# A change to a kernel

A Trainium2 kernel in Tile for eight cores. Each change is traced through the code before it is run; then its result is given, and at the end why.

## The inputs

From the reference program:

~~~python
kernel_name = 'mk_decoder_postln_d1_seqx_r8_d5aff5'
~~~

The reference program's inputs, by name, type and shape, before any split over the cores:

~~~text
x: bfloat16 [64, 64, 256]
ctx_2048: bfloat16 [64, 64, 256]
mask_1xSxS2_ff0: bfloat16 [1, 64, 64]
L0_attn_qkv: bfloat16 [256, 768]
L0_attn_o_proj: bfloat16 [256, 256]
L0_attn_gamma: bfloat16 [256]
L0_attn_beta: bfloat16 [256]
L0_xattn_Wq: bfloat16 [256, 2048]
L0_xattn_bq: bfloat16 [2048]
L0_xattn_Wk: bfloat16 [256, 512]
L0_xattn_bk: bfloat16 [512]
L0_xattn_Wv: bfloat16 [256, 512]
L0_xattn_bv: bfloat16 [512]
L0_xattn_Wo: bfloat16 [2048, 256]
L0_xattn_qn_w: bfloat16 [128]
L0_xattn_kn_w: bfloat16 [128]
L0_ffn_gate_w: bfloat16 [64, 256]
L0_ffn_gu_w: bfloat16 [64, 128, 256]
L0_ffn_dp_w: bfloat16 [64, 256, 64]
L0_ffn_sh_gate_w: bfloat16 [64, 256]
L0_ffn_sh_up_w: bfloat16 [64, 256]
L0_ffn_sh_down_w: bfloat16 [256, 64]
L0_ffn_sh_gate1_w: bfloat16 [1, 256]
~~~

## The kernel

This version passes the check below.

~~~python
import math
from contextlib import ExitStack
import concourse.bass as bass
from concourse import mybir
from concourse.kernels.custom_comms.mesh import tile_mesh_allgather_device
F32 = mybir.dt.float32
BF = mybir.dt.bfloat16
I32 = mybir.dt.int32
ALU = mybir.AluOpType
AF = mybir.ActivationFunctionType
AX = mybir.AxisListType
GROUPS = [list(range(8))]
SH = ("core_a", "core_b", "hbm")
NT = 4
def input_shard_spec():
    return {
        "x": (SH, None, None),
        "ctx_2048": (SH, None, None),
        "L0_ffn_gu_w": (None, SH, None),
        "L0_ffn_dp_w": (None, SH, None),
    }
def interleave(*gens):
    gens = list(gens)
    while gens:
        for g in list(gens):
            if next(g, "end") == "end":
                gens.remove(g)
def lock(*gens, skew=0):
    live = dict(enumerate(gens))
    step = 0
    while live:
        w = 0
        for t in list(live):
            if step >= t * skew:
                r = next(live[t], "end")
                if r == "end":
                    del live[t]
                else:
                    w += r or 0
        step += 1
        yield w
def chain(*gens):
    for g in gens:
        yield from g
def run(main, *fillers):
    for _ in main:
        for g, n in fillers:
            for _ in range(n):
                next(g, None)
def kernel(tc, ins, outs):
    nc = tc.nc
    out = outs[0]
    V, S, G, T = nc.vector, nc.scalar, nc.gpsimd, nc.tensor
    with ExitStack() as st:
        sb = st.enter_context(tc.sbuf_pool(name="const", bufs=1))
        wk = st.enter_context(tc.sbuf_pool(name="work", bufs=2))
        w4 = st.enter_context(tc.sbuf_pool(name="work4", bufs=4))
        w1 = st.enter_context(tc.sbuf_pool(name="work1", bufs=1))
        wb = st.enter_context(tc.sbuf_pool(name="big", bufs=6))
        wa = st.enter_context(tc.sbuf_pool(name="big2", bufs=2))
        wm = st.enter_context(tc.sbuf_pool(name="mid", bufs=5))
        psT = st.enter_context(tc.psum_pool(name="psT", bufs=1))
        psA = st.enter_context(tc.psum_pool(name="psA", bufs=3))
        psG = st.enter_context(tc.psum_pool(name="psG", bufs=3))
        psO = st.enter_context(tc.psum_pool(name="psO", bufs=1))
        S.preload_act_table_set("natural_log_exp_and_others")
        tpb = psT.tile([128, 2, 512], BF, name="tpb")
        tpn = [0]
        def tp_tile(shape):
            tpn[0] += 1
            n = math.prod(shape[1:])
            ap = tpb[0:shape[0], tpn[0] % 2, 0:n]
            return ap.rearrange("p (a b) -> p a b", a=shape[1]) if len(shape) == 3 else ap
        def load(name, shape, src, eng=None, dt=BF):
            t = sb.tile(shape, dt, name=name)
            (eng or nc.sync).dma_start(out=t[:], in_=src)
            return t
        xf = ins["x"].rearrange("b s h -> (b s) h")
        x_sb = load("x_sb", [128, NT, 256], xf.rearrange("(t p) h -> p t h", p=128))
        rows = sb.tile([6, 128], BF, name="rows")
        S.dma_start(out=rows[0:2, :], in_=ins["L0_attn_gamma"].rearrange("(k p) -> k p", p=128))
        S.dma_start(out=rows[2:4, :], in_=ins["L0_attn_beta"].rearrange("(k p) -> k p", p=128))
        qkv = load("qkv", [128, 2, 768], ins["L0_attn_qkv"].rearrange("(k p) n -> p k n", p=128))
        ctx = load("ctx", [128, NT, 256], ins["ctx_2048"].rearrange("b s h -> (b s) h").rearrange("(t p) h -> p t h", p=128))
        rows2 = sb.tile([4, 128], BF, name="rows2")
        S.dma_start(out=rows2[0:1, :], in_=ins["L0_xattn_qn_w"][:].unsqueeze(0))
        S.dma_start(out=rows2[1:2, :], in_=ins["L0_xattn_kn_w"][:].unsqueeze(0))
        S.dma_start(out=rows2[2:4, :], in_=ins["L0_ffn_sh_gate1_w"].rearrange("o (k p) -> (o k) p", p=128))
        Wk = load("Wk", [128, 2, 512], ins["L0_xattn_Wk"].rearrange("(k p) n -> p k n", p=128))
        brow = sb.tile([128, 3072], BF, name="brow")
        V.memset(brow[:], 0.0)
        G.dma_start(out=brow[0:1, 2048:2560], in_=ins["L0_xattn_bk"][:].unsqueeze(0))
        G.dma_start(out=brow[0:1, 2560:3072], in_=ins["L0_xattn_bv"][:].unsqueeze(0))
        G.dma_start(out=brow[0:1, 0:2048], in_=ins["L0_xattn_bq"][:].unsqueeze(0))
        msk = sb.tile([128, 64], BF, name="msk")
        for i in range(2):
            G.dma_start(out=msk[i * 64:(i + 1) * 64, :], in_=ins["mask_1xSxS2_ff0"][0])
        Wv = load("Wv", [128, 2, 512], ins["L0_xattn_Wv"].rearrange("(k p) n -> p k n", p=128))
        wo1 = load("wo1", [128, 2, 256], ins["L0_attn_o_proj"].rearrange("(k p) n -> p k n", p=128))
        gun = w1.tile([128, 8, 256], BF, name="gun")
        dpn = w1.tile([128, 32, 64], BF, name="dpn")
        gv = ins["L0_ffn_gu_w"].rearrange("e (q j) h -> j e q h", j=2)
        for j in range(2):
            nc.sync.dma_start(out=gun[j * 64:(j + 1) * 64, :, :], in_=gv[j])
        Wq = w1.tile([128, 2, 2048], BF, name="Wq", tag="wqe")
        nc.sync.dma_start(out=Wq[:], in_=ins["L0_xattn_Wq"].rearrange("(k p) n -> p k n", p=128))
        for j in range(2):
            nc.sync.dma_start(out=dpn[j * 64:(j + 1) * 64, :, :], in_=ins["L0_ffn_dp_w"][:, :, :])
        Wo = load("Wo", [128, 16, 256], ins["L0_xattn_Wo"].rearrange("(k p) n -> p k n", p=128))
        gwn = load("gwn", [64, 256], ins["L0_ffn_gate_w"][:, :])
        shn = sb.tile([128, 256], BF, name="shn")
        nc.sync.dma_start(out=shn[0:64, :], in_=ins["L0_ffn_sh_gate_w"][:, :])
        nc.sync.dma_start(out=shn[64:128, :], in_=ins["L0_ffn_sh_up_w"][:, :])
        shd = load("shd", [128, 2, 64], ins["L0_ffn_sh_down_w"].rearrange("(k p) i -> p k i", k=2))
        ident = sb.tile([128, 128], BF, name="ident")
        G.memset(ident[:], 0.0)
        G.affine_select(out=ident[:], in_=ident[:], compare_op=ALU.not_equal, fill=1.0, base=0,
                        pattern=[[-1, 128]], channel_multiplier=1)
        cm = sb.tile([128, 128], F32, name="cm")
        G.memset(cm[:], 0.0)
        G.affine_select(out=cm[:], in_=cm[:], compare_op=ALU.is_ge, fill=-1e30, base=0,
                        pattern=[[-1, 128]], channel_multiplier=1)
        G.affine_select(out=cm[:, 0:64], in_=cm[:, 0:64], compare_op=ALU.is_ge, fill=-1e30, base=63,
                        pattern=[[0, 64]], channel_multiplier=-1)
        ones = sb.tile([128, 1], BF, name="ones")
        V.memset(ones[:], 1.0)
        orow = sb.tile([128, 128], BF, name="orow")
        V.memset(orow[:], 1.0)
        e5 = sb.tile([128, 1], F32, name="e5")
        V.memset(e5[:], 1e-5)
        e6 = sb.tile([128, 1], F32, name="e6")
        V.memset(e6[:], 1e-6)
        mhalf = sb.tile([128, 4], F32, name="mhalf")
        V.memset(mhalf[:], -0.5)
        grp = {"kind": None, "prev": [], "cur": []}
        def act(kind, *a, **kw):
            i = S.activation(*a, **kw).ins
            if kind != grp["kind"]:
                grp["kind"], grp["prev"], grp["cur"] = kind, grp["cur"], []
            grp["cur"].append(i)
            for p in grp["prev"]:
                tc.add_manual_dep(i, p.name, mybir.DependencyInfo(mybir.DependencyClass.NoSync,
                                                                  mybir.DependencyReason.DATA), reason="act table group")
        def rstd_of(dst, var, eps, scale=1.0):
            act("E", dst, var, AF.Ln, bias=eps[:], scale=scale)
            act("E", dst, dst, AF.Exp, scale=-0.5)
        def pow_rstd(x, n, sfx=""):
            rs = w4.tile([128, n], F32, name=f"pw{n}{sfx}")
            G.tensor_tensor(out=rs[:], in0=x, in1=mhalf[:, 0:n], op=ALU.pow)
            return rs
        def ln_stats(y, table=False, sfx=""):
            stt = w4.tile([128, 6], F32, name="bnst" + sfx)
            V.bn_stats(out=stt[:], in_=y)
            mv = w4.tile([128, 2], F32, name="bnmv" + sfx)
            V.bn_aggr(out=mv[:], in_=stt[:])
            if not table:
                V.tensor_scalar(out=mv[:, 1:2], in0=mv[:, 1:2], scalar1=1e-5, scalar2=None, op0=ALU.add)
                return mv, pow_rstd(mv[:, 1:2], 1, sfx)
            rs = w4.tile([128, 1], F32, name="bnrs" + sfx)
            rstd_of(rs[:], mv[:, 1:2], e5)
            return mv, rs
        def ln_apply(eng, dst, y, mv, rs):
            eng.tensor_scalar(out=dst, in0=y, scalar1=mv[:, 0:1], scalar2=rs[:], op0=ALU.subtract, op1=ALU.mult)
        tpp = tp_tile([128, 6])
        T.transpose(tpp[:], rows[:], ident[0:6, 0:6])
        prA = sb.tile([128, 6], F32, name="prA")
        V.tensor_copy(out=prA[:, 0:4], in_=tpp[:, 0:4])
        gam = [prA[:, k:k + 1] for k in range(2)]
        bet = [prA[:, 2 + k:3 + k] for k in range(2)]
        xnT = sb.tile([128, 2, 512], BF, name="xnT")
        x2x = w1.tile([128, NT, 256], BF, name="x2x")
        qk1 = w1.tile([128, 4, 512], BF, name="qk1")
        v1 = sb.tile([128, NT, 256], BF, name="v1")
        def ring(t, kind, shape, dt):
            if t >= 2:
                return psG.tile(shape, dt, name="gu", tag="gu")
            return tp_tile(shape) if kind == "tp" else psA.tile(shape, dt, name=kind, tag=kind)
        def self_pre(t):
            xn = wk.tile([128, 256], BF, name="xn")
            mv, rs = ln_stats(x_sb[:, t, :], t < 2, "f" if t > 1 else "")
            ln_apply(V, xn[:], x_sb[:, t, :], mv, rs)
            G.tensor_tensor(out=x2x[:, t, :], in0=x_sb[:, t, :], in1=x_sb[:, t, :], op=ALU.add)
            yield
            tp = ring(t, "tp", [128, 2, 128], BF)
            for k in range(2):
                T.transpose(tp[:, k, :], xn[:, k * 128:(k + 1) * 128], ident[:])
            for k in range(2):
                V.tensor_scalar(out=xnT[:, k, t * 128:(t + 1) * 128], in0=tp[:, k, :], scalar1=gam[k],
                                scalar2=bet[k], op0=ALU.mult, op1=ALU.add)
            yield
        def self_proj(P):
            cs = slice(P * 256, P * 256 + 256)
            for m in range(2):
                ps = ring(2 * P, "mm", [128, 2, 256], F32)
                for n in range(2):
                    for k in range(2):
                        T.matmul(ps[:, n, :], lhsT=qkv[:, k, (m * 2 + n) * 128:(m * 2 + n + 1) * 128],
                                 rhs=xnT[:, k, cs], start=k == 0, stop=k == 1)
                S.copy(qk1[:, 2 * m:2 * m + 2, cs], ps[:])
            yield
            ps = ring(2 * P, "mm", [128, 2, 256], F32)
            for u in range(2):
                t = P * 2 + u
                for k in range(2):
                    T.matmul(ps[:, u, :], lhsT=xnT[:, k, t * 128:(t + 1) * 128],
                             rhs=qkv[:, k, 512:768], start=k == 0, stop=k == 1)
            S.copy(v1[:, P * 2:P * 2 + 2, :], ps[:])
            yield
        x1f = sb.tile([128, NT, 256], F32, name="x1f")
        x1 = sb.tile([128, NT, 256], BF, name="x1")
        x2 = x1f
        x2T = sb.tile([128, 2, 512], BF, name="x2T")
        WT = sb.tile([128, 512], BF, name="WT")
        sg = sb.tile([128, NT], F32, name="sg")
        def self_tile(t):
            ts = slice(t * 128, (t + 1) * 128)
            sps = ring(t, "mm", [128, 128], F32)
            for k in range(2):
                T.matmul(sps[:], lhsT=qk1[:, k, ts], rhs=qk1[:, 2 + k, ts], start=k == 0, stop=k == 1)
            ssb = wk.tile([128, 128], F32, name="ssb")
            V.scalar_tensor_tensor(out=ssb[:], in0=sps[:], scalar=1.0 / 16, in1=cm[:], op0=ALU.mult, op1=ALU.add)
            mx = w4.tile([128, 1], F32, name="mx1")
            V.tensor_reduce(out=mx[:], in_=ssb[:], axis=AX.X, op=ALU.max, negate=True)
            yield
            p1 = wk.tile([128, 128], BF, name="p1")
            sm = w4.tile([128, 1], F32, name="sm1")
            act("E", p1[:], ssb[:], AF.Exp, bias=mx[:], accum_out=sm[:])
            V.reciprocal(out=sm[:], in_=sm[:])
            tp = ring(t, "tp", [128, 128], BF)
            T.transpose(tp[:], p1[:], ident[:])
            pT = wk.tile([128, 128], BF, name="pT1")
            V.tensor_copy(out=pT[:], in_=tp[:])
            yield
            aps = ring(t, "mm", [128, 2, 128], F32)
            for k in range(2):
                T.matmul(aps[:, k, :], lhsT=v1[:, t, k * 128:(k + 1) * 128], rhs=pT[:], start=True, stop=True)
            aT = wk.tile([128, 2, 128], BF, name="aT1")
            S.copy(aT[:], aps[:])
            yield
            ops = ring(t, "mm", [128, 256], F32)
            for k in range(2):
                T.matmul(ops[:], lhsT=aT[:, k, :], rhs=wo1[:, k, :], start=k == 0, stop=k == 1)
            y = wk.tile([128, 256], F32, name="yf")
            V.scalar_tensor_tensor(out=y[:], in0=ops[:], scalar=sm[:], in1=x2x[:, t, :], op0=ALU.mult, op1=ALU.add)
            mv, rs = ln_stats(y[:], t < 2, "f" if t > 1 else "")
            ln_apply(V, x1[:, t, :], y[:], mv, rs)
            ln_apply(V, x1f[:, t, :], y[:], mv, rs)
            yield
        tpp = tp_tile([128, 4])
        T.transpose(tpp[:], rows2[:], ident[0:4, 0:4])
        prB = sb.tile([128, 4], F32, name="prB")
        V.tensor_copy(out=prB[:], in_=tpp[:])
        wqk = sb.tile([128, 1], F32, name="wqk")
        V.tensor_tensor(out=wqk[:], in0=prB[:, 0:1], in1=prB[:, 1:2], op=ALU.mult)
        guT = sb.tile([128, 8, 2048], BF, name="guT")
        dpT = sb.tile([128, 8, 1024], BF, name="dpT")
        def expert_weights():
            gul = w1.tile([128, 2, 8, 128], BF, name="gul")
            for k in range(2):
                for h in range(2):
                    tp = psO.tile([128, 4, 128], BF, name="mo", tag="mo")
                    for q in range(4):
                        T.transpose(tp[:, q, :], gun[:, h * 4 + q, k * 128:(k + 1) * 128], ident[:])
                    S.copy(gul[:, k, h * 4:h * 4 + 4], tp[:])
                    yield
            tile_mesh_allgather_device(tc, guT[:], gul[:].rearrange("p k q e -> p (k q e)"), "R p f -> S p R f",
                                       replica_groups=GROUPS)
            dpl = w1.tile([128, 32, 32], BF, name="dpl")
            for j in range(2):
                js = slice(j * 64, (j + 1) * 64)
                G.tensor_copy(out=dpl[js], in_=dpn[js].rearrange("p h (q j) -> p j q h", j=2)[:, j])
            tile_mesh_allgather_device(tc, dpT[:], dpl[:].rearrange("p q h -> p (q h)"), "R p f -> S p R f",
                                       replica_groups=GROUPS)
            yield
        guv = guT[:].rearrange("p r (k q e) -> p r k q e", k=2, q=8)
        dpv = dpT[:].rearrange("p r (q h) -> p q r h", q=32)
        ctxT = sb.tile([128, 2, 512], BF, name="ctxT")
        kT = sb.tile([128, 4, 512], BF, name="kT")
        v2 = sb.tile([128, NT, 512], BF, name="v2")
        def kv_tile(t):
            ts = slice(t * 128, (t + 1) * 128)
            tp = psG.tile([128, 2, 128], BF, name="gu", tag="gu")
            for k in range(2):
                T.transpose(tp[:, k, :], ctx[:, t, k * 128:(k + 1) * 128], ident[:])
            V.tensor_copy(out=ctxT[:, :, ts], in_=tp[:])
            yield
            ps = psG.tile([128, 4, 128], F32, name="gu", tag="gu")
            psf = ps[:].rearrange("p k d -> p (k d)")
            T.matmul(psf, lhsT=orow[:], rhs=brow[:, 2048:2560], start=True, stop=False)
            for k in range(2):
                T.matmul(psf, lhsT=ctxT[:, k, ts], rhs=Wk[:, k, :], start=False, stop=k == 1)
            ksq = wk.tile([128, 4, 128], BF, name="ksq")
            S.activation(ksq[:], ps[:], AF.Square)
            kss = w4.tile([128, 4], F32, name="kss")
            V.tensor_reduce(out=kss[:], in_=ksq[:], axis=AX.X, op=ALU.add)
            V.tensor_scalar(out=kss[:], in0=kss[:], scalar1=128e-6, scalar2=None, op0=ALU.add)
            kss = pow_rstd(kss[:], 4)
            kn = wk.tile([128, 4, 128], BF, name="kn")
            V.tensor_tensor(out=kn[:], in0=ps[:], in1=kss[:].unsqueeze(2).to_broadcast([128, 4, 128]), op=ALU.mult)
            yield
            tp = psG.tile([128, 4, 128], BF, name="gu", tag="gu")
            for k in range(4):
                T.transpose(tp[:, k, :], kn[:, k, :], ident[:])
            S.activation(kT[:, :, ts], tp[:], AF.Copy, scale=wqk[:])
            ps = psG.tile([128, 512], F32, name="gu", tag="gu")
            T.matmul(ps[:], lhsT=orow[:], rhs=brow[:, 2560:3072], start=True, stop=False)
            for k in range(2):
                T.matmul(ps[:], lhsT=ctxT[:, k, ts], rhs=Wv[:, k, :], start=False, stop=k == 1)
            S.copy(v2[:, t, :], ps[:])
            yield
        gwT = sb.tile([128, 2, 65], BF, name="gwT")
        shT = sb.tile([128, 2, 128], BF, name="shT")
        sdT = sb.tile([64, 2, 128], BF, name="sdT")
        def small_weights():
            tp = psO.tile([128, 2, 64], BF, name="mo", tag="mo")
            for k in range(2):
                T.transpose(tp[:, k, :], gwn[:, k * 128:(k + 1) * 128], ident[0:64, 0:64])
            V.tensor_copy(out=gwT[:, :, 0:64], in_=tp[:])
            V.tensor_copy(out=gwT[:, :, 64], in_=prB[:, 2:4])
            tp = psO.tile([128, 2, 128], BF, name="mo", tag="mo")
            for k in range(2):
                T.transpose(tp[:, k, :], shn[:, k * 128:(k + 1) * 128], ident[:])
            V.tensor_copy(out=shT[:], in_=tp[:])
            sps = psO.tile([64, 2, 128], BF, name="mo", tag="mo")
            for k in range(2):
                T.transpose(sps[:, k, :], shd[:, k, :], ident[:])
            V.tensor_copy(out=sdT[:], in_=sps[:])
            yield
        def cross_tile(t):
            def early(shape):
                return (psA if t < 2 else psG).tile(shape, F32, name="mm", tag="mm" if t < 2 else "gu")
            tp = tp_tile([128, 2, 128]) if t < 2 else psG.tile([128, 2, 128], BF, name="gu", tag="gu")
            for k in range(2):
                T.transpose(tp[:, k, :], x1[:, t, k * 128:(k + 1) * 128], ident[:])
            x1T = wk.tile([128, 2, 128], BF, name="x1T")
            V.tensor_copy(out=x1T[:], in_=tp[:])
            yield 0.5
            qT = wb.tile([128, 2, 16, 64], BF, name="qT", tag="b")
            sq = wb.tile([128, 2, 16, 64], BF, name="sq", tag="b")
            for g in range(4):
                ps = early([128, 4, 128])
                for h in range(4):
                    hh = slice((g * 4 + h) * 128, (g * 4 + h + 1) * 128)
                    T.matmul(ps[:, h, :], lhsT=brow[:, hh], rhs=orow[:], start=True, stop=False)
                    for k in range(2):
                        T.matmul(ps[:, h, :], lhsT=Wq[:, k, hh], rhs=x1T[:, k, :], start=False, stop=k == 1)
                qs = qT[:, :, g * 4:(g + 1) * 4, :]
                S.copy(qs.rearrange("p b h s -> p h b s"), ps[:].rearrange("p h (b s) -> p h b s", b=2))
                (V if g else G).tensor_tensor(out=sq[:, :, g * 4:(g + 1) * 4, :], in0=qs, in1=qs, op=ALU.mult)
                if g % 2:
                    yield 1.0
            ss = early([128, 8, 2])
            for j in range(8):
                for b in range(2):
                    T.matmul(ss[:, j, b:b + 1], lhsT=sq[:, b, 2 * j:2 * j + 2, :].rearrange("p h s -> p (h s)"),
                             rhs=ones[:], start=True, stop=True)
            rq = w4.tile([128, 16], F32, name="rq")
            rstd_of(rq[:], ss[:].rearrange("p j b -> p (j b)"), e6, 1.0 / 128)
            yield 1.0
            s2 = wb.tile([128, 16, 64], F32, name="s2", tag="b")
            for hf in range(2):
                ps = psA.tile([128, 8, 64], F32, name="mm", tag="mm")
                for jj in range(4):
                    j = hf * 4 + jj
                    for b in range(2):
                        T.matmul(ps[:, jj * 2 + b, :],
                                 lhsT=qT[:, b, 2 * j:2 * j + 2, :].rearrange("p h s -> p (h s)"),
                                 rhs=kT[:, j // 2, t * 128 + b * 64:t * 128 + b * 64 + 64], start=True, stop=True)
                h8 = slice(hf * 8, hf * 8 + 8)
                V.tensor_tensor(out=s2[:, h8, :], in0=ps[:],
                                in1=rq[:, h8].unsqueeze(2).to_broadcast([128, 8, 64]), op=ALU.mult)
                G.tensor_tensor(out=s2[:, h8, :], in0=s2[:, h8, :],
                                in1=msk[:].unsqueeze(1).to_broadcast([128, 8, 64]), op=ALU.add)
                yield 1.0
            mx = w4.tile([128, 16], F32, name="mx2")
            p = wm.tile([128, 16, 64], BF, name="p2", tag="m")
            sm = w4.tile([128, 16], F32, name="sm2")
            pT = wm.tile([128, 8, 128], BF, name="pT2", tag="m")
            for hf in range(2):
                h8 = slice(hf * 8, hf * 8 + 8)
                V.tensor_reduce(out=mx[:, h8], in_=s2[:, h8, :], axis=AX.X, op=ALU.max, negate=t < 2 and hf == 1)
                if t > 1 or hf == 0:
                    V.tensor_tensor(out=s2[:, h8, :], in0=s2[:, h8, :],
                                    in1=mx[:, h8].unsqueeze(2).to_broadcast([128, 8, 64]), op=ALU.subtract)
                yield 1.5
            act("E", p[:, 0:8, :], s2[:, 0:8, :], AF.Exp)
            if t > 1:
                act("E", p[:, 8:16, :], s2[:, 8:16, :], AF.Exp)
            else:
                for i in range(8, 16):
                    act("E", p[:, i, :], s2[:, i, :], AF.Exp, bias=mx[:, i:i + 1])
            yield 0.0
            for hf in range(2):
                h8 = slice(hf * 8, hf * 8 + 8)
                V.tensor_reduce(out=sm[:, h8], in_=p[:, h8, :], axis=AX.X, op=ALU.add)
                V.reciprocal(out=sm[:, h8], in_=sm[:, h8])
                G.tensor_tensor(out=p[:, h8, :], in0=p[:, h8, :],
                                in1=sm[:, h8].unsqueeze(2).to_broadcast([128, 8, 64]), op=ALU.mult)
            yield 1.5
            for hf in range(2):
                tp = tp_tile([128, 4, 128])
                for jj in range(4):
                    j = hf * 4 + jj
                    T.transpose(tp[:, jj, :], p[:, 2 * j:2 * j + 2, :].rearrange("p b e -> p (b e)"), ident[:])
                S.copy(pT[:, hf * 4:hf * 4 + 4, :], tp[:])
            yield 1.0
            aT = wa.tile([128, 16, 128], BF, name="aT2", tag="a")
            for kp in range(2):
                pss = [psA.tile([128, 2, 256], F32, name="mm", tag="mm") for b in range(2)]
                for kk in range(2):
                    kv = kp * 2 + kk
                    for b in range(2):
                        T.matmul(pss[b][:, kk, :], lhsT=v2[b * 64:b * 64 + 64, t, kv * 128:(kv + 1) * 128],
                                 rhs=pT[b * 64:b * 64 + 64, 2 * kv:2 * kv + 2, :].rearrange("p j c -> p (j c)"),
                                 start=True, stop=True)
                for b in range(2):
                    o = aT[:, kp * 8:kp * 8 + 8, b * 64:b * 64 + 64]
                    i = pss[b][:].rearrange("p k (h s) -> p (k h) s", s=64)
                    S.copy(o, i)
            yield 1.0
            ops = psA.tile([128, 256], F32, name="mm", tag="mm")
            for h in range(16):
                T.matmul(ops[:], lhsT=aT[:, h, :], rhs=Wo[:, h, :], start=h == 0, stop=h == 15)
            y = wk.tile([128, 256], F32, name="y")
            V.tensor_tensor(out=y[:], in0=ops[:], in1=x1f[:, t, :], op=ALU.add)
            mv, rs = ln_stats(y[:])
            x2b = wk.tile([128, 256], BF, name="x2b")
            ln_apply(V, x2b[:], y[:], mv, rs)
            ln_apply(V, x2[:, t, :], y[:], mv, rs)
            yield 1.5
            ts = slice(t * 128, (t + 1) * 128)
            tp = tp_tile([128, 2, 128])
            for k in range(2):
                T.transpose(tp[:, k, :], x2b[:, k * 128:(k + 1) * 128], ident[:])
            V.tensor_copy(out=x2T[:, :, ts], in_=tp[:])
            lps = psA.tile([128, 65], F32, name="mm", tag="mm")
            for k in range(2):
                T.matmul(lps[:], lhsT=x2T[:, k, ts], rhs=gwT[:, k, :], start=k == 0, stop=k == 1)
            lg = wk.tile([128, 65], F32, name="lg")
            V.tensor_copy(out=lg[:], in_=lps[:])
            yield 0.5
            m8 = w4.tile([128, 8], F32, name="m8")
            V.max(out=m8[:], in_=lg[:, 0:64])
            zap = wk.tile([128, 64], F32, name="zap")
            V.match_replace(out=zap[:], in_to_replace=m8[:], in_values=lg[:, 0:64], imm_value=-1e30)
            V.tensor_tensor(out=zap[:], in0=zap[:], in1=lg[:, 0:64], op=ALU.not_equal)
            nm = w4.tile([128, 1], F32, name="nm")
            de = wk.tile([128, 64], F32, name="de")
            sgt = sg[:, t:t + 1]
            if t < 2:
                V.tensor_scalar(out=nm[:], in0=m8[:, 0:1], scalar1=-1.0, scalar2=None, op0=ALU.mult)
                act("E", de[:], lg[:, 0:64], AF.Exp, bias=nm[:])
                V.tensor_scalar(out=sgt, in0=lg[:, 64:65], scalar1=-80.0, scalar2=None, op0=ALU.max)
                act("E", sgt, sgt, AF.Exp, scale=-1.0)
                V.tensor_scalar(out=sgt, in0=sgt, scalar1=1.0, scalar2=None, op0=ALU.add)
                V.reciprocal(out=sgt, in_=sgt)
            else:
                V.tensor_scalar(out=nm[:], in0=m8[:, 0:1], scalar1=-0.5, scalar2=None, op0=ALU.mult)
                th = wk.tile([128, 65], F32, name="ee")
                act("S", th[:, 0:64], lg[:, 0:64], AF.Tanh, bias=nm[:], scale=0.5)
                act("S", th[:, 64:65], lg[:, 64:65], AF.Tanh, scale=0.5)
                V.tensor_scalar(out=sgt, in0=th[:, 64:65], scalar1=0.5, scalar2=0.5, op0=ALU.mult, op1=ALU.add)
                V.tensor_scalar(out=de[:], in0=th[:, 0:64], scalar1=-1.0, scalar2=1.0, op0=ALU.mult, op1=ALU.add)
                V.reciprocal(out=de[:], in_=de[:])
                V.scalar_tensor_tensor(out=de[:], in0=th[:, 0:64], scalar=1.0, in1=de[:], op0=ALU.add, op1=ALU.mult)
            V.tensor_tensor(out=de[:], in0=de[:], in1=zap[:], op=ALU.mult)
            s8 = w4.tile([128, 1], F32, name="s8")
            V.tensor_reduce(out=s8[:], in_=de[:], axis=AX.X, op=ALU.add)
            V.reciprocal(out=s8[:], in_=s8[:])
            w = wk.tile([128, 2, 64], BF, name="w")
            V.tensor_scalar(out=w[:], in0=de[:].unsqueeze(1).to_broadcast([128, 2, 64]), scalar1=s8[:],
                            scalar2=None, op0=ALU.mult)
            yield 1.0
            tp = tp_tile([128, 128])
            T.transpose(tp[:], w[:].rearrange("p j e -> p (j e)"), ident[:])
            V.tensor_copy(out=WT[:, ts], in_=tp[:])
            yield 0.5
        outv = out.rearrange("b s h -> (b s) h").rearrange("(r t p) h -> p r t h", r=8, t=NT)
        def moe(t0, nt):
            hs = slice(t0 * 128, (t0 + nt) * 128)
            N = nt * 128
            nq = 2 // nt
            st = {}
            def gu_tile(n, shape=(128, 2, 256)):
                if t0 and n % 5 > 1:
                    return psA.tile(list(shape), F32, name="gu", tag="mm")
                return psG.tile(list(shape), F32, name="gu", tag="gu")
            def shared():
                gus = gu_tile(0, (64, 2, N))
                for g in range(2):
                    for k in range(2):
                        T.matmul(gus[:, g, :], lhsT=shT[:, k, g * 64:(g + 1) * 64], rhs=x2T[:, k, hs],
                                 start=k == 0, stop=k == 1)
                ssl = wk.tile([64, N], BF, name="ssl")
                act("S", ssl[:], gus[:, 0, :], AF.Silu)
                sit = wk.tile([64, N], BF, name="sit")
                V.tensor_tensor(out=sit[:], in0=gus[:, 1, :], in1=ssl[:], op=ALU.mult)
                st["ysh"] = ysh = w1.tile([128, nt, 256], F32, name=f"ysh{t0}")
                ps = gu_tile(1, (128, nt, 256))
                for u in range(nt):
                    T.matmul(ps[:, u, :], lhsT=sit[:, u * 128:(u + 1) * 128], rhs=sdT[:].rearrange("p k h -> p (k h)"),
                             start=True, stop=True)
                for u in range(nt):
                    V.scalar_tensor_tensor(out=ysh[:, u, :], in0=ps[:, u, :], scalar=sg[:, t0 + u:t0 + u + 1],
                                           in1=x2[:, t0 + u, :], op0=ALU.mult, op1=ALU.add)
                yield
            def experts():
                st["ops"] = ops = psO.tile([128, nt, 8, 32], F32, name="mo", tag="mo")
                for n in range(32 // nq):
                    gu = gu_tile(n, (128, 2, nq, N))
                    for j in range(nq):
                        q = n * nq + j
                        for g in range(2):
                            for k in range(2):
                                T.matmul(gu[:, g, j, :], lhsT=guv[:, g * 4 + q // 8, k, q % 8, :], rhs=x2T[:, k, hs],
                                         start=k == 0, stop=k == 1)
                    sl = w4.tile([128, nq, N], BF, name="sl")
                    act("S", sl[:], gu[:, 0], AF.Silu)
                    sw = w4.tile([128, nq, N], BF, name="sw")
                    (V if t0 or n % 4 == 3 else G).tensor_tensor(out=sw[:], in0=sl[:], op=ALU.mult,
                                                            in1=WT[:, hs].unsqueeze(1).to_broadcast([128, nq, N]))
                    it = w4.tile([128, nq, N], BF, name="it")
                    V.tensor_tensor(out=it[:], in0=gu[:, 1], in1=sw[:], op=ALU.mult)
                    for j in range(nq):
                        q = n * nq + j
                        for u in range(nt):
                            T.matmul(ops[:, u], lhsT=it[:, j, u * 128:(u + 1) * 128], rhs=dpv[:, q],
                                     start=q == 0 and u == 0, stop=q == 31, skip_group_check=True)
                    yield
            def end():
                ops, ysh = st["ops"], st["ysh"]
                ob = w1.tile([128, nt, 256], BF, name=f"ob{t0}")
                for u in range(nt):
                    y = wk.tile([128, 256], F32, name="y")
                    V.tensor_tensor(out=y[:], in0=ops[:, u].rearrange("p r h -> p (r h)"), in1=ysh[:, u, :], op=ALU.add)
                    mv, rs = ln_stats(y[:])
                    ln_apply(V, ob[:, u, :], y[:], mv, rs)
                for u in range(nt):
                    every = (wa if t0 < 2 else wb).tile([128, 8, 256], BF, name="every", tag="a" if t0 < 2 else "b")
                    tile_mesh_allgather_device(tc, every[:], ob[:, u, :], "R p f -> S p R f", replica_groups=GROUPS)
                    nc.sync.dma_start(out=outv[:, :, t0 + u, :], in_=every[:])
                yield
            return shared(), experts(), end()
        pairs = [(0, 1), (2, 3)]
        def front(P):
            a, b = pairs[P]
            yield from lock(self_pre(a), self_pre(b))
            yield from self_proj(P)
            yield from lock(self_tile(a), self_tile(b))
        def kvs(P):
            a, b = pairs[P]
            yield from lock(kv_tile(a), kv_tile(b))
        def trace(g, n=None):
            while n is None or n > 0:
                if next(g, "end") == "end":
                    return
                n = n - 1 if n else n
        run(front(0), (kvs(0), 1))
        trace(expert_weights())
        trace(small_weights())
        c0 = lock(cross_tile(0), cross_tile(1), skew=1)
        c1 = lock(cross_tile(2), cross_tile(3), skew=1)
        fill = chain(kvs(1), front(1))
        for _ in range(7):
            next(c0)
            trace(fill, 2)
        trace(fill)
        shA, moA, endA = moe(0, 2)
        shB, moB, endB = moe(2, 1)
        shC, moC, endC = moe(3, 1)
        m0 = chain(shA, moA)
        trace(c0)
        trace(c1, 5)
        for _ in range(3):
            trace(m0, 4)
            trace(c1, 1)
        trace(c1, 2)
        for _ in c1:
            trace(m0, 3)
        trace(m0)
        trace(shB)
        trace(moB, 2)
        trace(endA)
        trace(moB)
        trace(shC)
        trace(moC, 2)
        trace(endB)
        trace(moC)
        trace(endC)
~~~

## The check

Each version is built for the chip and then run in the instruction-level simulator with its race detector on. The run must end, and the outputs must be finite and agree with the reference within bounds. A version can fail by a data race, a semaphore race, a deadlock, NaN or inf, wrong values, a read of memory that it has not written, or a refusal by the build. The simulator fills memory that was never written with NaN and refuses most reads of bytes that still belong to an earlier tile. Tile gives a tile its slot at its first write; tiles of one tag take their slots in the order in which the code first writes them, while other ready work may be reordered; a deadlock over slots is found when the kernel is built.

## Change 1, to the kernel above

~~~diff
--- before.py
+++ after.py
@@ -555,16 +555,15 @@
                 if next(g, "end") == "end":
                     return
                 n = n - 1 if n else n
-        run(front(0), (kvs(0), 1))
-        trace(expert_weights())
-        trace(small_weights())
+        run(front(0), (front(1), 1))
+        fill = chain(kvs(0), kvs(1))
         c0 = lock(cross_tile(0), cross_tile(1), skew=1)
         c1 = lock(cross_tile(2), cross_tile(3), skew=1)
-        fill = chain(kvs(1), front(1))
-        for _ in range(7):
+        for _ in range(6):
             next(c0)
-            trace(fill, 2)
-        trace(fill)
+            trace(fill, 1)
+        late = chain(expert_weights(), small_weights())
+        trace(late)
         shA, moA, endA = moe(0, 2)
         shB, moB, endB = moe(2, 1)
         shC, moC, endC = moe(3, 1)
~~~

### Trace

1. The diff has one hunk, all at the tail of `kernel`, and every change is to tracing order.
   - `run(front(0), (kvs(0), 1))` becomes `run(front(0), (front(1), 1))`. It interleaves self attention of tiles 2, 3 with tiles 0, 1, and touches tags `xn`, `ssb`, `p1`, `pT1`, `aT1`, `yf`, `mm`, `gu`.
   - `fill` changes from `chain(kvs(1), front(1))` to `chain(kvs(0), kvs(1))`. It touches `ctxT`, `kT`, `v2` and tag `gu`.
   - The c0 loop goes from 7 trips with `trace(fill, 2)` to 6 trips with `trace(fill, 1)`.
   - `trace(fill)` is removed.
   - `expert_weights()` and `small_weights()` move after the loop as `late`, fully traced. They touch `gwT`, `shT`, `sdT`, `guT`, `dpT` and tag `mo`.

2. Is `front(1)` fully traced by `run`? `run` advances the filler once per yield of `front(0)`.
   - `lock` yields after every pass, including the pass in which its generators end.
   - `self_pre` has 2 yields, so its lock gives 3. `self_proj` gives 2. `self_tile` has 4 yields, so its lock gives 5. The total is 10.
   - `front(1)` has the same count, and 10 calls of `next(g, None)` reach its tenth yield, which is the empty last pass of the lock.
   - All instructions of tiles 2 and 3 are therefore emitted, so `x1`, `x1f` and `x2x` are written for all four tiles.

3. Can the new interleaving deadlock over slots? `xn` has `bufs=2`.
   - Code order writes xn0, xn1, then xn2, xn3 ahead of the transposes that release xn0.
   - xn2 waits for `T.transpose(tp[:, k, :], xn[...], ident[:])` of tile 0. That needs only xn0, `ident` and a half of `tpb`, and nothing from tile 2.
   - The later tags `ssb`, `p1`, `pT1`, `aT1`, `yf` are each first written in the order 0, 1, 2, 3. ssb2 waits on the Exp of tile 0, which needs p1 slot 0, already ahead of p1 of tile 2.
   - PSUM is split by `if t >= 2: return psG.tile(...)`, so tiles 0, 1 hold `mm` and tiles 2, 3 hold `gu`.
   - For `xn` and these later tags the slot waits point from a later tile to an earlier one, and tiles 0, 1 need nothing from tiles 2, 3, so a cycle is not likely here. `mx1` and `sm1` have four slots for four tiles.

4. Do the `act` groups add an edge that goes the wrong way? All activations in `front` and in the first part of `cross_tile` use kind "E", so `grp["prev"]` stays empty until the first "S". The added dependencies point only at earlier traced instructions. That closes the question for the moved part.

5. Are `gwT` and the expert weights in place before their readers?
   - `cross_tile` segments are: 1 x1T; 2 and 3 the q projection; 4 `ss` and `rq`; 5 and 6 the two halves of `s2`; then 7 and 8 max, 9 Exp, and so on.
   - Six calls of `next(c0)` take tile 0 through segment 6, and tile 1, skewed by one, through segment 5.
   - The read `rhs=gwT[:, k, :]` comes much later, at `lps`, in `trace(c0)`.
   - `late` is traced before `moe(...)` and `trace(c0)`, so `gwT`, `shT`, `sdT`, `guT` and `dpT` precede their readers. `mo` (`bufs=1`) is taken by the weights first and by `experts()` afterwards, in code order.

6. Is `kT` for tiles 0 and 1 traced before it is read? `kvs(0)` is a lock over two `kv_tile` generators with 3 yields each, hence 4 yields.
   - Trip 1: c0 segment 1, then `kvs(0)` piece 1 (`ctxT`).
   - Trip 2: piece 2 (`ksq`, `kn`).
   - Trip 3: piece 3, which runs `S.activation(kT[:, :, ts], ...)` and `S.copy(v2[:, t, :], ps[:])` for t = 0, 1.
   - Trip 4: the empty closing pass.
   - Tile 0 first reads `rhs=kT[:, j // 2, t * 128 + b * 64:...]` in segment 5, on trip 5. The write comes before it, so tiles 0 and 1 are served.

7. What is left of `fill` for tiles 2 and 3?
   - Trip 5: `chain` finds `kvs(0)` exhausted and enters `kvs(1)`, tracing piece 1, so `ctxT[:, :, 256:512]` is written.
   - Trip 6, the last: `kvs(1)` piece 2, so `kn` of tiles 2 and 3 is written.
   - Piece 3 of `kvs(1)` would need a seventh advance. The loop is `range(6)` with `trace(fill, 1)`, so no seventh comes from it.

8. Does anything later advance `fill`? The old `trace(fill)` is the removed line. The following line is `trace(late)`, and `late` holds only the weights. The remaining calls name `m0`, `c0`, `c1`, `shB`, `moB`, `shC`, `moC` and the ends; none names `fill`. Creating a generator does not run it, so piece 3 is never emitted.
   - Missing for t = 2 and 3: `S.activation(kT[:, :, ts], tp[:], AF.Copy, scale=wqk[:])`, covering `kT[:, :, 256:512]`.
   - Missing also: `S.copy(v2[:, t, :], ps[:])`, covering `v2[:, 2, :]` and `v2[:, 3, :]`.

9. Do other writers cover those bytes? `kT` and `v2` are `sb.tile` in the `bufs=1` pool, with no memset. The only lines that write them are the two in `kv_tile`.

10. Are the bytes read? `c1 = lock(cross_tile(2), cross_tile(3), skew=1)` is traced to the end.
    - Tile 2, segment 5, j = 0, b = 0 has `rhs=kT[:, 0, 256:320]`; b = 1 reads 320:384. Tile 3 reads 384:512.
    - The value matmul then has `lhsT=v2[b * 64:b * 64 + 64, t, ...]` with t = 2 and 3.
    - All of these are unwritten SBUF. Each tile was written in its first half, so a rule that a tile must have some first write is satisfied, and the build can go through.
    - In the simulator those bytes hold NaN, and the score matmul of tile 2 is the first to take them in.

11. Does the abandoned piece 2 cause trouble sooner? `kn` of tiles 2 and 3 is written and never read, and its slots in `wk` free after the write. The `gu` tiles of piece 2 are read by the Square and the multiply, so they release too. No wait is left open.

12. Weighing. The reordering of `front(1)` and of the weights holds. The certain fault, on every schedule, is that `kT[:, :, 256:512]` and `v2[:, 2:4, :]` have no writer, and `cross_tile(2)` and `cross_tile(3)` read them. The forecast is a failure as a read of memory never written. The same read may be reported as NaN, since the fill is NaN, but the unwritten read comes first.

Verdict before the run: it reads memory that it has not written, or goes out of bounds (chance of passing: 3 in 100).

### Result

The version read memory that it had not written, or went out of bounds.

~~~text
concourse.bass_interp.WorkerFailure: Worker process crashed during simulation: 1 (exit code 1), 2 (exit code 1), 3 (exit code 1), 4 (exit code 1), 5 (exit code 1), 6 (exit code 1), 7 (exit code 1), 8 (exit code 1)
Worker 1 raised RuntimeError: Attempt to read data for sbuf tensor kT_216 (id: 45) accessed memory that's uninitialized
(The other workers' errors are in this exception's `raised`, and on stderr.)
~~~

## Trying a fix

Step 8 found this fault. The message's `kT_216` is the `kT` whose columns 256:512 lose their writer when `trace(fill)` goes; `v2[:, 2:4, :]` loses its writer too. The repair must emit the third piece of `kvs(1)` before `c1`, so `fill` is drained right after the loop.

~~~diff
--- before.py
+++ after.py
@@ -563,4 +563,5 @@
             next(c0)
             trace(fill, 1)
+        trace(fill)
         late = chain(expert_weights(), small_weights())
         trace(late)
~~~

Draining `fill` writes `kT[:, :, 256:512]` and the last two tiles of `v2` before `cross_tile(2)` reads them. The added piece takes `gu` slots whose earlier users are all traced and need nothing later, and it releases both `kn` slots. The early `front(1)` and the late weights stay. A hidden race or slot cycle in the later gathers remains possible, but the same data dependencies hold as before, so passing is likely. Chance of passing: 90 in 100.

The patched version passed the check.

The run confirms that draining `fill` suffices; the patched version was not run on a chip. It cures the fault: two advances remain, the third piece of `kvs(1)` and the empty closing pass. The reordering of `front(1)` and of the weights stays, and only the removal of `trace(fill)` is undone. Calling `trace(fill, 2)` in the six trips, twelve advances for eight yields, would be another place to mend; no run tested that.

## Why change 1 failed

The deciding rule is in the code: a Python generator emits only what it is advanced through, and `chain` passes on the empty closing yield of each `lock`, so that yield costs an advance too.

Before the change the loop's 7 × 2 = 14 advances already covered the 4 + 10 yields of `chain(kvs(1), front(1))`, and `trace(fill)` found nothing left to emit. With six advances for eight yields it is needed.

A chip would be harmed as well: by the code, tiles 2 and 3 would attend over whatever bytes SBUF held (not run).

The trace in hindsight. Steps 7 to 10 decided it. The recounts hold: 10 yields for each `front`, 4 for each `kvs`, segments 5 and 6 for the two halves of `s2`, columns 256 to 511 unwritten. The result settles step 10's expectation that the build goes through: the failure came from a simulation worker, as an unwritten read and not as NaN. The orders closed in steps 2 to 5 agree with the patched version passing with `front(1)` and the weights still moved. The runs showed no second fault.

To carry over. When a change to a generator-driven schedule alters trip counts or removes a final drain, count the advances against the yields, empty closing yields of `lock` included, and see that every piece that writes a later-read tile is emitted.
